# A change to a kernel

A Trainium2 kernel in raw Bass. Each change is traced through the code before it is run; then its result is given, and at the end why.

## The inputs

From the reference program:

~~~python
kernel_name = 'mk_perceiver_d2_seqx_r4_6d7c9e'
~~~

The reference program's inputs, by name, type and shape:

~~~text
x: float32 [1, 128, 256]
ctx_1024: float32 [1, 12544, 256]
mask_BxSxS2_ff1: float32 [1, 128, 12544]
L0_xattn_Wq: float32 [256, 256]
L0_xattn_bq: float32 [256]
L0_xattn_Wk: float32 [256, 256]
L0_xattn_bk: float32 [256]
L0_xattn_Wv: float32 [256, 256]
L0_xattn_bv: float32 [256]
L0_attn_ln1_w: float32 [256]
L0_attn_ln1_b: float32 [256]
L0_attn_q_w: float32 [64, 256]
L0_attn_q_b: float32 [64]
L0_attn_k_w: float32 [64, 256]
L0_attn_k_b: float32 [64]
L0_attn_v_w: float32 [256, 256]
L0_attn_v_b: float32 [256]
L0_attn_o_w: float32 [256, 256]
L0_attn_o_b: float32 [256]
L0_attn_ln2_w: float32 [256]
L0_attn_ln2_b: float32 [256]
L0_attn_f1_w: float32 [1024, 256]
L0_attn_f1_b: float32 [1024]
L0_attn_f2_w: float32 [256, 1024]
L0_attn_f2_b: float32 [256]
L0_ffn_w_gate: float32 [1024, 256]
L0_ffn_w_up: float32 [1024, 256]
L0_ffn_w_down: float32 [256, 1024]
L1_xattn_Wq: float32 [256, 256]
L1_xattn_bq: float32 [256]
L1_xattn_Wk: float32 [256, 256]
L1_xattn_bk: float32 [256]
L1_xattn_Wv: float32 [256, 256]
L1_xattn_bv: float32 [256]
L1_xattn_Wo: float32 [256, 256]
L1_xattn_bo: float32 [256]
L1_attn_time_decay: float32 [256]
L1_attn_time_first: float32 [256]
L1_attn_time_mix: float32 [256]
L1_attn_combined_mix: float32 [256]
L1_attn_Wk: float32 [256, 256]
L1_attn_Wv: float32 [256, 256]
L1_attn_Wr: float32 [256, 256]
L1_attn_Wo: float32 [256, 256]
L1_ffn_w1: float32 [1024, 256]
L1_ffn_conv_w: float32 [1024, 1, 3]
L1_ffn_conv_b: float32 [1024]
L1_ffn_w2: float32 [256, 1024]
~~~

## The kernel

This version passes the check below. Parts that the changes do not touch are left out, as marked.

~~~python
from contextlib import ExitStack
import concourse.bass as bass
from concourse import mybir
ALU = mybir.AluOpType
ACT = mybir.ActivationFunctionType
F32 = mybir.dt.float32
BF16 = mybir.dt.bfloat16
AX_X = mybir.AxisListType.X
P = 128
D = 256
DC = D // P
H = 16
HD = D // H
# ... lines 14 to 17 left out
GT = 8
GK = GT * P
NG = -(-NB // GT)
HALF = GK // 2
VW = 32
FF = 1024
# ... lines 24 to 26 left out
ROUND = 12582912.0
MASK_SCALE = 1e-4
LN_EPS = 1e-5
BLOCKS = 2 * NG
SPLIT = 4
LONE_FROM = 2
def perceiver(nc, a, out):
    with ExitStack() as ctx:
        def sb(name, shape, dt=F32):
            return ctx.enter_context(nc.sbuf_tensor(name, shape, dt))
        signals = {}
        def sig(name):
            if name not in signals:
                signals[name] = ctx.enter_context(nc.semaphore(name))
            return signals[name]
        ps_scores = ctx.enter_context(nc.psum_tensor("ps_scores", [P, 4, 512], F32))
        ps_max = ctx.enter_context(nc.psum_tensor("ps_max", [P, 2, 512], F32))
        ps_proj = ctx.enter_context(nc.psum_tensor("ps_proj", [P, 512], F32))
        ps_out = ctx.enter_context(nc.psum_tensor("ps_out", [P, 512], F32))
        ctx_t = [sb(f"ctx_t{b}", [P, GT, DC, P]) for b in range(3)]
        masks = sb("masks", [P, 4 * GK])
        mask_n = [masks[:, GK * b:GK * (b + 1)] for b in range(2)]
        mask_t = [masks[:, GK * (2 + b):GK * (3 + b)] for b in range(2)]
        k_full = [sb(f"k_full{b}", [P, DC, GK]) for b in range(3)]
        k_high = [sb(f"k_high{b}", [P, DC, GK], BF16) for b in range(2)]
        values = [sb(f"values{b}", [P, GT, H, VW]) for b in range(2)]
        probs = sb("probs", [P, 4, 8 * P])
        q_pad = sb("q_pad", [P, DC, 2 * P])
        q_high = sb("q_high", [P, DC, 2, P], BF16)
# ... lines 56 to 66 stand in the diff
        ident16 = sb("ident16", [P, P], BF16)
        causal = sb("causal", [P, P])
        ones = sb("ones", [P, P])
        minus16 = sb("minus16", [P, P], BF16)
        wq = [sb(f"wq{l}", [P, DC, D]) for l in range(2)]
        wk = [sb(f"wk{l}", [P, DC, D]) for l in range(2)]
        wv = [sb(f"wv{l}", [P, DC, D]) for l in range(2)]
        wo = sb("wo", [P, DC, D])
        bq = [sb(f"bq{l}", [P, D]) for l in range(2)]
# ... lines 76 to 88 left out
        def cut(r, sizes):
            at, got = 0, []
# ... lines 91 to 116 left out
        def w_stage(n):
            at = 2 * FF * n if n < 3 else 4 * DC * D + 2 * FF * (n - 3)
            return room_w[:, at:at + 2 * FF]
        PIECE = 512
        PIECES = 2 * FF // PIECE
# ... lines 122 to 134 stand in the diff
            return NB * (m // NG) + GT * (m % NG)
        def halves(m):
            return -(-size(m) // 4)
        def key_units(m):
            return DC * halves(m)
        def value_units(m):
            return -(-size(m) // 2)
# ... lines 142 to 155 left out
        def stage(m, t=0):
            return m + max(0, min(m - NG, 2)) + int(is_split(m) and t >= SPLIT)
        def in_stage(m, t):
            return t - SPLIT if is_split(m) and t >= SPLIT else t
# ... lines 160 to 162 left out
        def tiles_to(s):
            m, first = block_of(s)
            return tile0(m) + (SPLIT if first else size(m))
        def ends_stage(m, t):
            return t == size(m) - 1 or is_split(m) and t == SPLIT - 1
        STAGES_OF = ((0, NG), (NG, BLOCKS + 2))
        CHAINS = {(NG, SPLIT - 2): NG + 1, (NG, 5): NG + 2, (NG + 1, 0): NG + 3}
        def chained(m, t):
            if (m, t) in CHAINS:
                return CHAINS[m, t]
            if m == NG or m % NG + 1 == NG:
                return None
            return stage(m + 1) if t == (CHAIN_AT if size(m + 1) == GT else LONE_FROM) else None
        def rowed(m, t):
            return stage(m, SPLIT) if is_split(m) and t == SPLIT - 1 else stage(m + 1) if t == ROWS_AT and m % NG + 1 < NG else None
# ... lines 178 to 189 left out
        def max_of(m, j):
            if halves(m) == 1:
# ... lines 192 to 202 stand in the diff
            l, n = divmod(m, NG)
            own, now, ahead = (0, 0, 0), (0, 0, 0), (0, 0, 0)
# ... lines 205 to 207 left out
            elif m == NG + 1:
                own = (2, 0, 0) if t == 0 else own
                now = ((0, 0, 2), (2, 0, 2), (2, 2, 2), (2, 2, 2), (2, 2, 2), (2, 0, 2), (2, 2, 0), (0, 0, 0))[t]
            elif m == 0:
                now = (2, 2, 2) if 0 < t < 3 else (2, 0, 2) if t < CHAIN_AT else (2, 0, 0) if t == CHAIN_AT else now
            elif n + 1 < NG and size(m + 1) < GT:
                now = ((2, 0, 2), (2, 0, 2), (2, 0, 0))[t] if t < 3 else now
            elif n + 1 < NG and t <= CHAIN_AT:
                now = (2, 0, 2 if t < CHAIN_AT else 0)
            if n + 2 < NG and m != NG:
                ahead = (0, 0, 2) if t == CHAIN_AT else (2, 0, 2) if t > CHAIN_AT else ahead
            return own, now, ahead
# ... lines 220 to 227 stand in the diff
                return "w_read", 1
            return None
        for l in range(2):
            done = {NG * l: (2 * H, H)[l]}
            read = {bank: maxima0(NG * l) + (2 * H, H)[l] for bank in range(2)}
# ... lines 233 to 238 left out
            for m in range(NG * l, NG * (l + 1)):
                for t in range(size(m)):
                    counts = count_at(m, t)
                    MAXIMA[m, t] = []
                    for k in range(3):
# ... lines 244 to 248 left out
                        for to, count in zip((m, m + 1, m + 2), counts):
                            at = done.get(to, 0)
# ... lines 251 to 274 left out
        def turn_bank(m, t):
            return ps_proj[:, :] if lone(m, t) else ps_max[:, TURN_BANK[m, t], :]
# ... lines 277 to 313 left out
        def _(sp):
            def need(name, value):
                if value > 0:
                    sp.wait_ge(sig(name), value)
            def row(dst, name, n, said):
                sp.dma_start(dst, a[name].rearrange("(o n) -> o n", o=1).to_broadcast([P, n])).then_inc(sig(said), 16)
            def col(dst, name):
                sp.dma_start(dst, a[name]).then_inc(sig("consts"), 16)
            def load_ctx(m):
                need("v_ready", values0(m - 2))
                need("k_ready", keys0(m - 2))
                first = GT * (m % NG)
                sp.dma_start(ctx_t[m % 3][:, 0:size(m), :, :], a["ctx_t"][:, first:first + size(m)]).then_inc(sig(f"ctx_loaded{m % 3}"), 16)
            def load_first_ctx(half):
                at = slice(4 * half, 4 * (half + 1))
                sp.dma_start(ctx_t[0][:, at, :, :], a["ctx_t"][:, at]).then_inc(sig(f"first_ctx{half}"), 16)
            def load_mask_n(m):
                need("max_free", maxima0(m - 1))
                first = GT * m
                sp.dma_start(three(mask_n[m % 2], GT)[:, 0:size(m), :], a["mask_n"][:, first:first + size(m)]).then_inc(sig(f"mask_n_loaded{m % 2}"), 16)
            def load_mask_t(m):
                need("scores_biased", tile0(m - 1))
                need("bias_added", 2 * tile0(m - 1))
                first = GT * m
                sp.dma_start(three(mask_t[m % 2], GT)[:, 0:size(m), :],
                             a["mask_t"][:, first:first + size(m)].rearrange("p t o q -> p (t o) q")).then_inc(sig(f"mask_t_loaded{m % 2}"), 16)
# ... lines 340 to 404 left out
        def _(pool):
            def need(name, value):
                if value > 0:
                    pool.wait_ge(sig(name), value)
            nc.gpsimd.memset(ident[:, :], 0.0).then_inc(sig("pool_fill"), 1)
            nc.gpsimd.memset(ident16[:, :], 0.0).then_inc(sig("pool_fill"), 1)
            nc.gpsimd.memset(causal[:, :], 1.0).then_inc(sig("pool_fill"), 1)
            pool.wait_ge(sig("pool_fill"), 3)
            for t in (ident, ident16):
                nc.gpsimd.affine_select(out=t[:, :], in_=t[:, :], compare_op=ALU.not_equal, fill=1.0, base=0,
# ... lines 415 to 422 stand in the diff
            pool.wait_ge(sig("values_filled"), 2)
            for b in range(2):
                nc.gpsimd.memset(values[b][:, :, :, HD:HD + 1], 1.0).then_inc(sig("values_filled"), 1)
            def bias(m, part):
# ... lines 427 to 429 left out
                nc.gpsimd.tensor_scalar(t, t, 1.0, 10000.0, ALU.subtract, ALU.mult).then_inc(sig("bias_t"), 1)
            def ternary(i):
                n, step, piece = i // (3 * PIECES), i // PIECES % 3, i % PIECES
                cols = slice(PIECE * piece, PIECE * (piece + 1))
# ... lines 434 to 438 left out
                if step == 0:
                    ins = nc.gpsimd.tensor_scalar(w, w, w_scale[:, n:n + 1], -1.0, ALU.mult, ALU.max)
                elif step == 1:
                    ins = nc.gpsimd.tensor_scalar(w, w, 1.0, ROUND, ALU.min, ALU.add)
                else:
                    ins = nc.gpsimd.tensor_scalar(tern[n][:, cols], w, ROUND, None, ALU.subtract)
                ins.then_inc(sig("tern_rounded"), 1)
            def high(m, c):
                pool.wait_ge(sig("k_copied"), keys0(m) + halves(m) * (c + 1))
                need("max_ready", maxima0(m - 1))
                keys = slice(0, P * size(m))
                nc.gpsimd.tensor_copy(k_high[m % 2][:, c, keys], k_full[m % 3][:, c, keys]).then_inc(sig("k_high"), 1)
            def add_bias(m, t):
                T = tile0(m) + t
                for k in range(2):
                    pool.wait_ge(sig("scores_copied"), 2 * T + k + 1)
                    if k == 0 and t in (0, 4):
                        pool.wait_ge(sig("bias_t"), 2 * m + 1 + (t > 0))
# ... lines 457 to 471 stand in the diff
                nc.gpsimd.tensor_copy(k_high[0][:, 0, cols], k_full[0][:, 0, cols]).then_inc(sig("first_high"), 1)
            high(0, 1)
            for part in range(2):
                bias(0, part)
# ... lines 476 to 483 stand in the diff
                    if l == 0 and not lone(m, t):
# ... lines 485 to 500 stand in the diff
                            pool.wait_ge(sig("down_ready"), 1)
                        c, k = FC // 2 + m - TAPS_AT, t // 2
# ... lines 503 to 510 stand in the diff
                            if (k, c) == (NG, 0):
                                pool.wait_ge(sig("ln1_applied"), 1)
# ... lines 513 to 529 left out
        def _(act):
            def need(name, value):
                if value > 0:
                    act.wait_ge(sig(name), value)
# ... lines 534 to 556 left out
            def keys_out(m, j, bank=ps_proj):
# ... lines 558 to 562 left out
                nc.scalar.activation(k_full[m % 3][:, oc, half_cols(m, half)], bank[:, 0:width(m)], ACT.Identity,
                                     bias=bk[m // NG][:, oc:oc + 1]).then_inc(sig("k_copied"), 1)
            def values_out(m, u, bank=ps_proj):
                act.wait_ge(sig("v_ready"), values0(m) + u + 1)
                at = tiles_of(u)
                if m > 1:
# ... lines 569 to 586 stand in the diff
                need("pv_done", T - 1)
                for k in range(2):
                    nc.scalar.copy(prob(T, 1)[:, 512 * k:512 * (k + 1)], ps_scores[:, 2 + k, :]).then_inc(sig("scores_copied"), 1)
            def exp_in_place(m, t, half):
                T = tile0(m) + t
                if lone(m, t):
                    act.wait_ge(sig("last_biased"), 2 * lone_at(m, t) + 2 - half)
                else:
                    act.wait_ge(sig(("scores_biased", "bias_added")[half]), (T + 1, 2 * T + 2)[half])
                nc.scalar.activation(prob(T, half), prob(T, half), ACT.Exp).then_inc(sig(f"exp_done{half}"), 1)
            def exp_scores(m, t, half):
                T = tile0(m) + t
# ... lines 599 to 610 stand in the diff
                if keys_at(m, t):
                    keys_out(*keys_at(m, t))
# ... lines 613 to 618 left out
            for l in range(2):
# ... lines 620 to 641 left out
                        if u in (7, 8):
                            abs_sum(u - 7)
# ... lines 644 to 656 stand in the diff
                            projected(m, t)
                        elif l == 0:
# ... lines 659 to 665 stand in the diff
                            exp_in_place(m, t, 1)
                        else:
                            exp_scores(m, t, int(lone(m, t)))
# ... lines 669 to 676 stand in the diff
                    between_out(0)
# ... lines 678 to 682 left out
                    nc.scalar.activation(feat_e, feat_e, ACT.Exp).then_inc(sig("feat_exp"), 1)
# ... lines 684 to 720 left out
            nc.scalar.activation(kk, kk, ACT.Exp).then_inc(sig("k_exp"), 1)
            act.wait_ge(sig("krv_ready"), 2)
            nc.scalar.activation(num, ps_scores[:, 2, 0:D], ACT.Exp, scale=-1.0).then_inc(sig("r_exp"), 1)
            for first in (2 * D, 0):
                act.wait_ge(sig("exponents"), 1 + int(first == 0))
                nc.scalar.activation(ee[:, first:first + 2 * D], dd[:, first:first + 2 * D], ACT.Exp).then_inc(sig("exps"), 1)
# ... lines 727 to 749 left out
        def _(dve):
            links = [0]
            def link(ins):
                links[0] += 1
                ins.then_inc(sig("dve_link"), 1)
                dve.wait_ge(sig("dve_link"), links[0])
            def note(ins):
                links[0] += 1
                ins.then_inc(sig("dve_link"), 1)
            def out_(ins, name, value=1):
                ins.then_inc(sig(name), 1)
                dve.wait_ge(sig(name), value)
            def need(name, value):
                if value > 0:
                    dve.wait_ge(sig(name), value)
            v = nc.vector
            def ln(k, src, dst, then):
# ... lines 767 to 770 left out
                ins = v.tensor_scalar(dst, src, stat[:, 6:7], stat[:, 10:11], ALU.subtract, ALU.mult)
# ... lines 772 to 778 left out
            def ln_quant(k, src, dst, wn, at, name):
                link(v.bn_stats(stat[:, 0:6], src))
                ins = v.bn_aggr(stat[:, 6:8], stat[:, 0:6])
                ins.then_inc(sig("ln_var"), 1)
# ... lines 783 to 786 left out
                dve.wait_ge(sig("dve_link"), links[0])
# ... lines 788 to 793 left out
                for n, w in enumerate(wn):
                    v.tensor_scalar(stat[:, at + n:at + n + 1], stat[:, 33:34], w_inv[:, w:w + 1], None, ALU.mult).then_inc(sig("scales_made"), 1)
# ... lines 796 to 800 left out
            def quant_halves(src, dst, w, at, arrived, name):
# ... lines 802 to 804 left out
                dve.wait_ge(sig("dve_link"), links[0])
# ... lines 806 to 808 left out
                for half in range(2):
                    cols = slice(512 * half, 512 * (half + 1))
                    rounded(src(half), tmp_big(FF)[:, cols], dst[:, cols]).then_inc(sig(name), 1)
                note(v.tensor_scalar(stat[:, at:at + 1], stat[:, 13:14], 1.0 / 127.0, w_inv[:, w:w + 1], ALU.mult, ALU.mult))
                dve.wait_ge(sig("dve_link"), links[0])
            def tmp_big(width):
                return probs[:, 0, 0:width]
            def maximum(m, j):
# ... lines 817 to 821 left out
                if m < NG:
# ... lines 823 to 825 left out
                    ins = v.tensor_tensor_reduce(unread[:, j % 2, 0:width(m)], max_bank(m, j)[:, 0:width(m)], mask_n[m % 2][:, half_cols(m, half)],
                                                 1.0, -3e38, ALU.add, ALU.max, tile_max[:, h, half:half + 1])
                else:
                    ins = v.tensor_reduce(tile_max[:, h, half:half + 1], max_bank(m, j)[:, 0:width(m)], AX_X, ALU.max)
                ins.then_inc(sig("max_free"), 1)
# ... lines 831 to 837 left out
            def chain(m):
                c = sig("max_chain")
                of, first = block_of(m)
                one = first or halves(of) == 1
                dve.wait_ge(sig("max_free"), maxima0(of) + (H if one else 2 * H))
                ins = v.tensor_reduce(block_max[:, :], tile_max[:, :, 0:1] if one else tile_max[:, :, :], AX_X, ALU.max)
                if m < NG:
                    link(ins)
                    ins = v.scalar_tensor_tensor(out=block_max[:, :], in0=block_max[:, :], scalar=1 / MASK_SCALE,
# ... lines 847 to 857 stand in the diff
                out_(v.tensor_scalar(w_mean[:, cols], sums, 1.0 / (FF * D), 1e-5, ALU.mult, ALU.max), "w_read", 1 + cols.start // 3)
                link(v.reciprocal(w_scale[:, cols], w_mean[:, cols]))
                out_(v.tensor_copy(w_inv[:, cols], w_mean[:, cols]), "w_scaled", 1 + cols.start // 3)
# ... lines 861 to 864 left out
            def late_ternary(n):
                w = w_stage(n)
# ... lines 867 to 877 stand in the diff
                    dve.wait_ge(sig("bias_t"), 2 * m + 1 + (t > 0))
                dve.wait_ge(sig("scores_ready"), 2 * T + 1)
                need("pv_done", T - 1)
                v.tensor_tensor(prob(T, 0).rearrange("p (h q) -> p h q", h=8),
                                ps_scores[:, 0:2, :].rearrange("p a (h q) -> p (a h) q", q=P),
                                three(mask_t[m % 2], GT)[:, t, :].unsqueeze(1).to_broadcast([P, 8, P]),
# ... lines 884 to 890 left out
            def bias_last(m, t):
                T = tile0(m) + t
                dve.wait_ge(sig("bias_t"), 2 * m + 1 + (t >= 4))
                need("pv_done", T - 1)
                for half in (1, 0):
                    dve.wait_ge(sig("scores_ready"), 2 * T + 1 + half)
                    v.tensor_tensor(prob(T, half).rearrange("p (h q) -> p h q", h=8),
                                    scores_in(m, t, half).rearrange("p a (h q) -> p (a h) q", q=P),
# ... lines 899 to 905 stand in the diff
            dve.wait_ge(sig("x_loaded"), 16)
            hd = lambda t: t.rearrange("p (h d) -> p h d", h=H)
            for l in range(2):
# ... lines 909 to 915 left out
                qz5 = qz.rearrange("p (y e z d) -> p y e z d", y=2, z=2, d=HD)
                for zz in range(2):
                    def of_half(x):
                        return x.rearrange("p (e z d) -> p e z d", z=2, d=HD)[:, :, zz, :]
                    if l == 0:
                        ins = v.tensor_scalar(qz5[:, zz, :, zz, :], of_half(qf), HD ** -0.5, None, ALU.mult)
                    else:
# ... lines 923 to 930 stand in the diff
                        maximum(0, j)
                else:
                    for i in range(H // 2):
# ... lines 934 to 938 left out
                for n in range(NG):
                    m = NG * l + n
                    for t in range(size(m)):
# ... lines 942 to 945 left out
                        if l == 0 and lone(m, t):
# ... lines 947 to 954 stand in the diff
                            dve.wait_ge(sig("consts"), 16 * 10)
                            dve.wait_ge(sig("vectors"), 16 * 5 * DC)
                            note(v.tensor_tensor(xs[0][:, :], xs[0][:, :], bv[:, :], ALU.add))
                            dve.wait_ge(sig("q_bias1"), 16)
                            v.tensor_scalar(bq[1][:, :], bq[1][:, :], HD ** -0.5, None, ALU.mult).then_inc(sig("q_bias_scaled"), 1)
# ... lines 960 to 965 left out
                        if (m, t) == (0, WEIGHTS_AT):
                            weight_scales(turn_bank(m, t)[:, 0:3], slice(0, 3), "w_sums")
                        for k, j in behind_weighing:
                            maximum(k, j)
                        if chained(m, t):
                            chain(chained(m, t))
                        if m + 2 < NG and t in (4, 5):
# ... lines 973 to 981 stand in the diff
                else:
                    link(ins)
                if l == 0:
# ... lines 985 to 1020 left out
                    def gated(half):
                        cols = slice(512 * half, 512 * (half + 1))
# ... lines 1023 to 1033 left out
            dve.wait_ge(sig("dve_link"), links[0])
# ... lines 1035 to 1047 left out
            for c in range(DC):
# ... lines 1049 to 1054 left out
                ins = v.scalar_tensor_tensor(out=xm3[:, c, :], in0=(before, after)[c], scalar=c_mix[:, c:c + 1], in1=xm3[:, c, :],
                                             op0=ALU.mult, op1=ALU.add)
                ins.then_inc(sig("xm_ready"), 1)
# ... lines 1058 to 1064 left out
            dve.wait_ge(sig("dve_link"), links[0])
# ... lines 1066 to 1068 left out
            v.tensor_tensor(d4[:, 3], kk3, pm3[:, :, 1:P + 1], ALU.subtract).then_inc(sig("exponents"), 1)
# ... lines 1070 to 1072 left out
            v.tensor_tensor(d4[:, 1], uk3, three(den), ALU.subtract).then_inc(sig("exponents"), 1)
# ... lines 1074 to 1082 left out
            dve.wait_ge(sig("dve_link"), links[0])
# ... lines 1084 to 1089 left out
            v.reciprocal(three(den)[:, 0, :], three(den)[:, 0, :]).then_inc(sig("den_inverse"), 1)
# ... lines 1091 to 1100 left out
            for half in range(2):
                dve.wait_ge(sig("w1_ready"), half + 1)
                v.tensor_tensor(hp[:, 4 * half:4 * half + 4, 1:P + 1], ps_scores[:, half, :].rearrange("p (c t) -> p c t", t=P),
                                step_row.unsqueeze(1).to_broadcast([P, 4, P]), ALU.mult).then_inc(sig("hidden_ready"), 1)
# ... lines 1105 to 1120 left out
        def _(pe):
            mm, tr = nc.tensor.matmul, nc.tensor.transpose
            def need(name, value):
                if value > 0:
                    pe.wait_ge(sig(name), value)
# ... lines 1126 to 1139 left out
            def values_whole(m, u, bank):
                l, at = m // NG, tiles_of(u)
# ... lines 1142 to 1158 left out
            def values_in(m, u, bank=ps_proj):
                l, at = m // NG, tiles_of(u)
# ... lines 1161 to 1185 left out
            def product(m, j, bank):
                c, half, zz, g = max_of(m, j)
                rows = slice(32 * g, 32 * (g + 1))
                mm(bank[:, 0:width(m)], q_high[rows, c, zz, :],
                   k_high[m % 2][rows, c, half_cols(m, half)], start=True, stop=True).then_inc(sig("max_ready"), 1)
            def maximum(m, j):
                J = maxima0(m) + j
                if m == 0 and j in (0, H // 2):
                    pe.wait_ge(sig("first_high"), 1 + j // (H // 2))
# ... lines 1195 to 1215 left out
            def scores(m, t):
                T = tile0(m) + t
                if in_stage(m, t) == 0:
                    pe.wait_ge(sig("max_copied"), stage(m, t) + 1)
# ... lines 1220 to 1228 left out
                elif m > NG or t > 0:
                    pe.wait_ge(sig("exp_done0"), T - int(spare(m, t)))
                    pe.wait_ge(sig("exp_done1"), T)
                banks = [scores_in(m, t, g // 2)[:, g % 2, :] for g in range(4)]
                for g in range(4):
                    rows = slice(32 * g, 32 * (g + 1))
                    mm(banks[g], minus16[rows, :], max_rows[stage(m, t) % 2][rows, :], start=True, stop=True)
                for c in range(DC):
                    for g in range(4):
                        rows = slice(32 * g, 32 * (g + 1))
                        last = mm(banks[g][:, D * c:D * (c + 1)], k_full[m % 3][rows, c, P * t:P * (t + 1)],
                                  q_pad[rows, c, :], start=False, stop=True, skip_group_check=True)
                        if c == DC - 1 and g % 2 == 1:
                            last.then_inc(sig("scores_ready"), 1)
            def weigh(m, t):
                T = tile0(m) + t
                if t == 0:
# ... lines 1246 to 1284 stand in the diff
                    return
                if lone(m, t):
# ... lines 1287 to 1304 stand in the diff
                    pe.wait_ge(sig(read_by[0][0]), read_by[0][1])
                read_by[0] = then
            def projections(m, t):
                if keys_at(m, t):
                    k, j = keys_at(m, t)
                    proj_free(("k_copied", keys0(k) + j + 1))
# ... lines 1311 to 1340 left out
            for l in range(2):
# ... lines 1342 to 1374 left out
                else:
                    for i in range(H // 2):
                        pair_maximum(NG, i)
                        if i in BESIDE_AT:
                            beside_in(BESIDE_AT.index(i))
                    beside_read(1)
# ... lines 1381 to 1387 stand in the diff
                    for j in range(FIRST_AHEAD):
                        maximum(1, j)
                    pe.wait_ge(sig("k_copied"), 7)
                for n in range(NG):
                    m = NG * l + n
                    for t in range(size(m)):
# ... lines 1394 to 1404 left out
                        if (m, t) == LATE_AT:
                            proj_free(("w_scaled", 2))
                            pe.wait_ge(sig("late_sums"), 2)
                            mm(ps_proj[:, 0:2], ones[:, :], w_sum[:, 3:5], start=True, stop=True).then_inc(sig("late_w_sums"), 1)
# ... lines 1409 to 1412 left out
                            maximum(k, j)
                if l == 0:
# ... lines 1415 to 1429 stand in the diff
                    turn_apart(xn).then_inc(sig("turned"), 1)
                    pe.wait_ge(sig("turned_copied"), 2)
# ... lines 1432 to 1435 left out
                    for n in range(2):
                        last = tr(ps_max[0:FEAT, 0, P * n:P * (n + 1)], feat[:, FEAT * n:FEAT * (n + 1)], ident[:, :])
                    last.then_inc(sig("feat_turned"), 1)
                    pe.wait_ge(sig("feat_t_ready"), 1)
                    mm(ps_proj[:, 0:P], feat_t[0:FEAT, P:2 * P], feat_t[0:FEAT, 0:P], start=True, stop=True).then_inc(sig("att_ready"), 1)
                    pe.wait_ge(sig("att_masked"), 1)
                    pe.wait_ge(sig("v_one"), 1)
                    mm(ps_proj[:, 0:D + 1], att, vone[:, 0:D + 1], start=True, stop=True).then_inc(sig("num_ready"), 1)
# ... lines 1444 to 1480 left out
                    for half in range(2):
                        pe.wait_ge(sig("hq_made"), half + 1)
                        for c in range(4):
                            at = 512 * half + P * c
# ... lines 1485 to 1514 left out
            mm(ps_proj[:, 0:D], three(num)[:, 1, :], w_kvro[:, 3, 1, :], start=False, stop=True).then_inc(sig("rwkv_ready"), 1)
# ... lines 1516 to 1521 left out
            tr(ps_proj[:, 0:P], stat[:, 24:25].to_broadcast([P, P]), ident[:, :]).then_inc(sig("step_rows"), 1)
# ... lines 1523 to 1554 left out
def laid_out(inputs):
    import numpy as np
    def cols(w):
# ... lines 1558 to 1604 left out
~~~

## The check

Each version is built for the chip and then run in the instruction-level simulator with its race detector on. The run must end, and the outputs must be finite and agree with the reference within bounds. A version can fail by a data race, a semaphore race, a deadlock, NaN or inf, wrong values, a read of memory that it has not written, or a refusal by the build. The simulator fills memory that was never written with NaN and refuses most reads of bytes that still belong to an earlier tile.

## Change 1, to the kernel above

~~~diff
--- before.py
+++ after.py
@@ -56,11 +56,11 @@
         unread = sb("unread", [P, 2, HALF], BF16)
         tile_max = sb("tile_max", [P, H, 2])
         block_max = sb("block_max", [P, H])
-        max_wide = [sb(f"max_wide{b}", [P, 4, 4, 32], BF16) for b in range(2)]
+        max_of_head = [sb(f"max_of_head{b}", [P, H], BF16) for b in range(2)]
         max_rows = [sb(f"max_rows{b}", [P, 4 * P], BF16) for b in range(2)]
-        max_step = [sb(f"max_step{b}", [P, H]) for b in range(2)]
-        decay = [sb(f"decay{b}", [P, H]) for b in range(2)]
-        out_t = sb("out_t", [P, 512])
+        max_step = sb("max_step", [P, 4 * P])
+        decay = sb("decay", [P, 4 * P])
+        out_t = decay
         acc = sb("acc", [P, H, HD + 1])
         rden = sb("rden", [P, H])
         ident = sb("ident", [P, P])
@@ -122,13 +122,11 @@
         TERN_AT = (1, 2, 5, 7)
         def prob(T, half):
             return probs[:, (2 * T + half) % 4, :]
-        HEADS = [[8 * c + 2 * g + z for c in range(2) for g in (2 * half, 2 * half + 1) for z in range(2)] for half in range(2)]
+        HEADS = [[8 * c + 2 * g + z for z in range(2) for c in range(2) for g in (2 * half, 2 * half + 1)] for half in range(2)]
         def place(h):
             return 4 * (h % 8 // 2 % 2) + 2 * (h // 8) + h % 2
         def run_max(m):
-            return max_wide[m % 2][:, :, :, 0:1].rearrange("p (c z) g o -> p c g (z o)", c=DC)
-        def by_head(x):
-            return x[:, :].rearrange("p (c g z) -> p c g z", c=DC, z=2)
+            return max_of_head[m % 2][:, :]
         def size(m):
             return min(GT, NB - GT * (m % NG))
         def tile0(m):
@@ -192,11 +190,13 @@
                 return j // 8, 0, j // 4 % 2, j % 4
             c, half, zz, g = j // 16, j // 8 % 2, j // 4 % 2, j % 4
             return (half, c, zz, g) if is_split(m) else (c, half, zz, g)
-        def sums_turned_in(m, t):
-            return in_stage(m, t) == SUMS_AT and stage(m, t) > STAGES_OF[m // NG][0]
+        def decayed_in(m, t):
+            return in_stage(m, t) == 0 and stage(m, t) > STAGES_OF[m // NG][0]
+        def decays(s):
+            return s - int(s > NG)
         def before_mask(m, t, count):
             return count if m >= NG or m == 0 and count_at(m, t)[1][1] else min(count, 1)
-        SUMS_AT, WEIGHTS_AT = 1, 2
+        WEIGHTS_AT = 2
         CHAIN_AT, ROWS_AT = 6, 7
         FIRST_AHEAD = 2
         def count_at(m, t):
@@ -220,8 +220,6 @@
         MAXIMA, MAX_BANK, MAX_AFTER = {}, {}, {}
         TURN_BANK, TURN_AFTER, BEHIND_TURN = {}, {}, {}
         def turns_in(m, t):
-            if sums_turned_in(m, t):
-                return "acc_added", stage(m, t)
             if rowed(m, t):
                 return "max_copied", rowed(m, t) + 1
             if (m, t) == (0, WEIGHTS_AT):
@@ -415,8 +413,6 @@
                                         pattern=[[-1, P]], channel_multiplier=1).then_inc(sig("idents"), 1)
             nc.gpsimd.affine_select(out=causal[:, :], in_=causal[:, :], compare_op=ALU.is_ge, fill=0.0, base=0,
                                     pattern=[[1, P]], channel_multiplier=-1).then_inc(sig("idents"), 1)
-            for b in range(2):
-                nc.gpsimd.memset(max_wide[b][:, :, :, :], 0.0).then_inc(sig("wide_filled"), 1)
             pool.wait_ge(sig("xn_ready"), 1)
             for b in range(2):
                 nc.gpsimd.memset(values[b][:, :, :, HD:VW], 0.0).then_inc(sig("values_filled"), 1)
@@ -457,15 +453,10 @@
                     p = prob(T, 1)[:, 512 * k:512 * (k + 1)].rearrange("p (h q) -> p h q", h=4)
                     nc.gpsimd.tensor_tensor(p, p, three(mask_t[m % 2], GT)[:, t, :].unsqueeze(1).to_broadcast([P, 4, P]),
                                             ALU.add).then_inc(sig("bias_added"), 1)
-            def max_change(m):
-                pool.wait_ge(sig("max_chain"), 2 * m + 2)
-                need("decay_ready", m - 1)
-                nc.gpsimd.tensor_tensor(by_head(max_step[m % 2]), run_max(m - 1), run_max(m), ALU.subtract).then_inc(sig("max_changes"), 1)
-            def decay_sums(m):
-                pool.wait_ge(sig("decay_ready"), m + 1)
-                need("acc_added", m)
-                nc.gpsimd.tensor_tensor(acc[:, :, :], acc[:, :, :], decay[m % 2][:, :].unsqueeze(2).to_broadcast([P, H, HD + 1]),
-                                        ALU.mult).then_inc(sig("acc_decayed"), 1)
+            def max_change(s):
+                pool.wait_ge(sig("max_copied"), s + 1)
+                need("decay_ready", 3 * (decays(s) - 1))
+                nc.gpsimd.tensor_tensor(max_step[:, :], max_rows[(s - 1) % 2][:, :], max_rows[s % 2][:, :], ALU.subtract).then_inc(sig("max_changes"), 1)
             for half in range(2):
                 cols = slice(HALF * half, HALF * (half + 1))
                 pool.wait_ge(sig("k_copied"), half + 1)
@@ -476,8 +467,6 @@
             high(1, 0)
             for m in range(BLOCKS):
                 l, n = divmod(m, NG)
-                if n == 0:
-                    max_change(m)
                 if m == 0:
                     high(1, 1)
                 for t in range(size(m)):
@@ -485,16 +474,14 @@
                         add_bias(m, t)
                     if t == 0 and 2 <= m + 1 < BLOCKS and m + 1 not in (NG, NG + 1) and size(m + 1) == GT:
                         high(m + 1, 1)
-                    if in_stage(m, t) == 0 and stage(m, t) > STAGES_OF[l][0]:
-                        decay_sums(stage(m, t) - 1)
                     if 0 < m <= 9 and t in TERN_AT:
                         ternary(4 * (m - 1) + TERN_AT.index(t))
                     if t == 3 and m + 2 < BLOCKS and m + 2 not in (NG, NG + 1):
                         high(m + 2, 0)
                         if size(m + 2) < GT:
                             high(m + 2, 1)
-                    if chained(m, t):
-                        max_change(chained(m, t))
+                    if rowed(m, t):
+                        max_change(rowed(m, t))
                     if TAPS_AT <= m < TAPS_AT + FC // 2 and t in (1, 3, 5):
                         if m == TAPS_AT and t == 1:
                             pool.wait_ge(sig("consts"), 16 * 10)
@@ -503,8 +490,6 @@
                         nc.gpsimd.tensor_scalar(tap(c, k), ident[:, :], conv_w[:, c, k:k + 1], None, ALU.mult).then_inc(sig("taps"), 1)
                     if m + 1 == NG - 1 and t == 4:
                         bias(m + 1, 0)
-                if n == NG - 1:
-                    decay_sums(stage(m, size(m) - 1))
                 if m == NG - 1:
                     for k in (NG, NG + 1):
                         for c in range(DC):
@@ -569,18 +554,20 @@
                     act.wait_ge(sig("pv_done"), tile0(m - 2) + min(at.stop, size(m - 2)))
                 nc.scalar.copy(values[m % 2][:, at, :, 0:HD],
                                bank[:, 0:D * (at.stop - at.start)].rearrange("p (t h d) -> p t h d", h=H, d=HD)).then_inc(sig("v_copied"), 1)
-            def max_out(m):
-                act.wait_ge(sig("max_changes"), m + 1)
-                need("acc_decayed", m - 1)
-                nc.scalar.activation(decay[m % 2][:, :], max_step[m % 2][:, :], ACT.Exp).then_inc(sig("decay_ready"), 1)
-            def rows_out(m, bank=ps_proj[:, :].bitcast(BF16)[:, 0:4 * P]):
+            def decay_out(s):
+                act.wait_ge(sig("max_changes"), decays(s))
+                need("acc_decayed", decays(s) - 1)
+                for to, of, cols in ((slice(0, P), slice(0, P), slice(0, D)), (slice(0, 64), slice(64, P), slice(D, 2 * D)),
+                                     (slice(64, P), slice(0, 64), slice(D, 2 * D))):
+                    nc.scalar.activation(decay[to, cols], max_step[of, cols], ACT.Exp).then_inc(sig("decay_ready"), 1)
+            def rows_out(m, bank=ps_proj[:, :]):
                 act.wait_ge(sig("max_turned"), m + 1)
                 if m > 1:
                     act.wait_ge(sig("scores_ready"), 2 * tiles_to(m - 2))
+                    act.wait_ge(sig("max_changes"), decays(m - 1))
                 nc.scalar.copy(max_rows[m % 2][:, :], bank).then_inc(sig("max_copied"), 1)
             def sums_out(m):
                 act.wait_ge(sig("pv_done"), tiles_to(m))
-                need("sums_turned", m)
                 nc.scalar.copy(out_t[:, :], ps_out[:, :]).then_inc(sig("sums_copied"), 1)
             def copy_second(T):
                 act.wait_ge(sig("scores_ready"), 2 * T + 2)
@@ -599,12 +586,9 @@
                 act.wait_ge(sig("scores_ready"), 2 * T + half + 1)
                 need("pv_done", T - 1)
                 nc.scalar.activation(prob(T, half), scores_in(m, t, half).rearrange("p a n -> p (a n)"), ACT.Exp).then_inc(sig(f"exp_done{half}"), 1)
-            def stage_sums(m, t):
-                if in_stage(m, t) == 0 and stage(m, t) > STAGES_OF[m // NG][0]:
-                    sums_out(stage(m, t) - 1)
             def lent_out(m, t):
-                if m >= NG:
-                    stage_sums(m, t)
+                if decayed_in(m, t):
+                    decay_out(stage(m, t))
                 if rowed(m, t):
                     rows_out(rowed(m, t), turn_bank(m, t))
             def projected(m, t):
@@ -644,13 +628,11 @@
                 rows_out(NG * l)
                 if l == 0:
                     first_out(len(FIRST) - 1)
-                max_out(NG * l)
                 for n in range(NG):
                     m = NG * l + n
                     for t in range(size(m)):
                         T = tile0(m) + t
                         if l == 0 and lone(m, t):
-                            stage_sums(m, t)
                             exp_in_place(m, t, 1)
                             exp_in_place(m, t, 0)
                             lent_out(m, t)
@@ -659,7 +641,6 @@
                             copy_second(T)
                             if T == 0:
                                 abs_sum(2)
-                            stage_sums(m, t)
                             lent_out(m, t)
                             exp_in_place(m, t, 0)
                             projected(m, t)
@@ -669,8 +650,6 @@
                             exp_scores(m, t, 1 - int(lone(m, t)))
                             lent_out(m, t)
                             projected(m, t)
-                        if rowed(m, t):
-                            max_out(rowed(m, t))
                 sums_out(STAGES_OF[l][1] - 1)
                 if l == 0:
                     root_table()
@@ -847,11 +826,8 @@
                                                  in1=mask_shift.to_broadcast([P, H]), op0=ALU.mult, op1=ALU.add)
                 ins.then_inc(c, 1)
                 dve.wait_ge(c, 2 * m + 1)
-                if m < 2:
-                    dve.wait_ge(sig("wide_filled"), 2)
                 need("max_turned", m - 1)
-                need("max_changes", m)
-                v.tensor_tensor(run_max(m), by_head(block_max), run_max(m - 1), ALU.max).then_inc(c, 1)
+                v.tensor_tensor(run_max(m), block_max[:, :], run_max(m - 1), ALU.max).then_inc(c, 1)
                 dve.wait_ge(c, 2 * m + 2)
             def weight_scales(sums, cols, ready):
                 dve.wait_ge(sig(ready), 1)
@@ -867,11 +843,18 @@
                 link(v.tensor_scalar(w, w, w_scale[:, n:n + 1], -1.0, ALU.mult, ALU.max))
                 link(v.tensor_scalar(w, w, 1.0, ROUND, ALU.min, ALU.add))
                 v.tensor_scalar(tern[n][:, :], w, ROUND, None, ALU.subtract).then_inc(sig("late_ternary"), 1)
-            def add_sums(m, bank=ps_proj):
-                dve.wait_ge(sig("acc_decayed"), m + 1)
-                dve.wait_ge(sig("sums_turned"), m + 1)
-                v.tensor_tensor(acc[:, :, :], acc[:, :, :], bank[:, :].rearrange("p (h w) -> p h w", h=H)[:, :, 0:HD + 1],
-                                ALU.add).then_inc(sig("acc_added"), 1)
+            def decay_sums(s):
+                dve.wait_ge(sig("decay_ready"), 3 * decays(s))
+                dve.wait_ge(sig("pv_done"), tiles_to(s - 1))
+                v.tensor_tensor(ps_out[:, :], ps_out[:, :], decay[:, :], ALU.mult).then_inc(sig("acc_decayed"), 1)
+            def take_sums(l):
+                dve.wait_ge(sig("sums_turned"), l + 1)
+                for at, g0, n in ((0, 0, 4), (2 * P, 2, 2), (2 * P + 64, 0, 2)):
+                    h = H // 2 * (at > 0) + 2 * g0
+                    to = acc[:, h:h + 2 * n, :].rearrange("p (g z) w -> p z g w", z=2)
+                    sums = ps_proj[:, 2 * P * (at > 0):2 * P * (at > 0) + 2 * P].rearrange("p (z j w) -> p z j w", z=2, j=4)
+                    note(v.tensor_copy(to, sums[:, :, at % P // 32:at % P // 32 + n, 0:HD + 1]))
+                dve.wait_ge(sig("dve_link"), links[0])
             def bias_first(m, t):
                 T = tile0(m) + t
                 if t in (0, 4):
@@ -899,7 +882,7 @@
                                     three(mask_t[m % 2], GT)[:, t, :].unsqueeze(1).to_broadcast([P, 8, P]),
                                     ALU.add).then_inc(sig("last_biased"), 1)
             out_(v.memset(ones[:, :], 1.0), "ones_set")
-            link(v.memset(minus16[:, :], -1.0))
+            link(v.memset(minus16[:, :], -1.0 / 32))
             link(v.memset(ln_eps, LN_EPS))
             link(v.memset(mask_shift, -1 / MASK_SCALE))
             link(v.memset(ln_eps2, LN_EPS * LN_EPS))
@@ -923,8 +906,6 @@
                         ins = v.scalar_tensor_tensor(out=qz5[:, zz, :, zz, :], in0=of_half(ps_proj[:, 0:D]), scalar=HD ** -0.5,
                                                      in1=of_half(bq[1][:, :]), op0=ALU.mult, op1=ALU.add)
                     ins.then_inc(sig("qz_ready"), 1)
-                dve.wait_ge(sig("wide_filled"), 2)
-                v.memset(acc[:, :, :], 0.0)
                 link(v.memset(run_max(NG * l - 1), -1e30))
                 if l == 0:
                     for j in range(2 * H):
@@ -947,8 +928,8 @@
                             bias_last(m, t)
                         elif l == 0:
                             bias_first(m, t)
-                        if sums_turned_in(m, t):
-                            add_sums(stage(m, t) - 1, turn_bank(m, t))
+                        if decayed_in(m, t):
+                            decay_sums(stage(m, t))
                         for k, j in behind_scores[early:]:
                             maximum(k, j)
                         if (m, t) == (BIAS_AT, 2):
@@ -973,9 +954,10 @@
                             mask_bias(m + 1, t - 4)
                         for k, j in ahead:
                             maximum(k, j)
-                add_sums(STAGES_OF[l][1] - 1)
-                dve.wait_ge(sig("acc_added"), STAGES_OF[l][1])
-                link(v.reciprocal(rden[:, :], acc[:, :, HD]))
+                take_sums(l)
+                ins = v.reciprocal(rden[:, :], acc[:, :, HD])
+                ins.then_inc(sig("sums_taken"), 1)
+                dve.wait_ge(sig("sums_taken"), l + 1)
                 ins = v.tensor_tensor(hd(xn[:, :] if l else probs[:, 1, 0:D]), acc[:, :, 0:HD], rden[:, :].unsqueeze(2).to_broadcast([P, H, HD]), ALU.mult)
                 if l == 1:
                     out_(ins, "ov_ready")
@@ -1246,39 +1228,35 @@
                     pe.wait_ge(sig("v_copied"), values0(m + 1))
                     if m == 0:
                         pe.wait_ge(sig("k_copied"), 8)
-                if in_stage(m, t) == 0:
-                    need("sums_copied", stage(m, t))
+                if decayed_in(m, t):
+                    pe.wait_ge(sig("acc_decayed"), decays(stage(m, t)))
+                elif t == 0:
+                    need("sums_copied", m // NG)
                 first = int(lone(m, t))
                 for half in (first, 1 - first):
                     if half == first or m < NG or lone(m, t):
                         pe.wait_ge(sig(f"exp_done{half}"), T + 1)
                     for j, h in enumerate(HEADS[half]):
-                        g, c, o = h % 4, h // 4, place(h)
+                        g, c, o = (h // 2 + 2 * (h // 8)) % 4, 2 * (h // 8) + h % 2, place(h)
                         last = mm(ps_out[VW * g:VW * (g + 1), P * c:P * (c + 1)], values[m % 2][:, t, h, :],
-                                  prob(T, half)[:, P * o:P * (o + 1)], start=(in_stage(m, t) == 0 and half == first and j < 4), stop=ends_stage(m, t),
+                                  prob(T, half)[:, P * o:P * (o + 1)], start=(t == 0 and m % NG == 0 and half == first and j < 4), stop=True,
                                   skip_group_check=True)
                     if m < NG and lone(m, t) and half == first:
                         proj_free(None)
                         mm(ps_proj[0:32, 0:P], ident[:, 0:32], ident[:, :], start=True, stop=True)
                 last.then_inc(sig("pv_done"), 1)
-            def turn_sums(m, bank=ps_proj):
-                pe.wait_ge(sig("sums_copied"), m + 1)
+            def turn_sums(l):
+                pe.wait_ge(sig("sums_copied"), l + 1)
                 for c in range(4):
-                    last = tr(bank[:, P * c:P * (c + 1)], out_t[:, P * c:P * (c + 1)], ident[:, :])
+                    last = tr(ps_proj[:, P * c:P * (c + 1)], out_t[:, P * c:P * (c + 1)], ident[:, :])
                 last.then_inc(sig("sums_turned"), 1)
-            def sums_in_quarters(m, bank):
-                pe.wait_ge(sig("sums_copied"), m + 1)
-                for c in range(4):
-                    for g in range(4):
-                        rows = slice(32 * g, 32 * (g + 1))
-                        last = mm(bank[rows, P * c:P * (c + 1)], out_t[:, P * c + 32 * g:P * c + 32 * (g + 1)], ident[:, :], start=True, stop=True)
-                last.then_inc(sig("sums_turned"), 1)
-            def max_in_quarters(m, bank):
+            def turn_max(m, bank):
                 pe.wait_ge(sig("max_chain"), 2 * m + 2)
                 for r in range(4):
                     for g in range(4):
-                        rows = slice(32 * g, 32 * (g + 1))
-                        last = mm(bank[rows, P * r:P * (r + 1)], max_wide[m % 2][:, r, g, :], ident16[:, :], start=True, stop=True)
+                        h = 8 * (r // 2) + 2 * g + r % 2
+                        last = mm(bank[32 * g:32 * (g + 1), P * r:P * (r + 1)], max_of_head[m % 2][:, h:h + 1].to_broadcast([P, 32]), ident16[:, :],
+                                  start=True, stop=True)
                 last.then_inc(sig("max_turned"), 1)
             def turns(m, t):
                 if not turns_in(m, t):
@@ -1287,18 +1265,11 @@
                     proj_free(turns_in(m, t))
                 else:
                     pe.wait_ge(sig("max_free"), TURN_AFTER[m, t])
-                if sums_turned_in(m, t):
-                    sums_in_quarters(stage(m, t) - 1, turn_bank(m, t))
-                elif rowed(m, t):
-                    max_in_quarters(rowed(m, t), turn_bank(m, t))
+                if rowed(m, t):
+                    turn_max(rowed(m, t), turn_bank(m, t))
                 else:
                     pe.wait_ge(sig("abs_sums"), 3)
                     mm(turn_bank(m, t)[:, 0:3], ones[:, :], w_sum[:, 0:3], start=True, stop=True).then_inc(sig("w_sums"), 1)
-            def turn_max(m, bank=ps_proj):
-                pe.wait_ge(sig("max_chain"), 2 * m + 2)
-                for r in range(4):
-                    last = tr(bank[:, :].bitcast(BF16)[:, P * r:P * (r + 1)], max_wide[m % 2][:, r, :, :].rearrange("p g w -> p (g w)"), ident16[:, :])
-                last.then_inc(sig("max_turned"), 1)
             read_by = [None]
             def proj_free(then):
                 if read_by[0]:
@@ -1381,7 +1352,7 @@
                 read_by[0] = ("max_copied", NG * l + 1)
                 if l == 1:
                     idle_products(1, ps_proj)
-                turn_max(NG * l)
+                turn_max(NG * l, ps_proj)
                 if l == 1:
                     beside_read(2)
                 if l == 0:
@@ -1415,15 +1386,15 @@
                     proj_free(None)
                     idle_products(2, ps_proj)
                 weigh(NG * l + NG - 1, size(NG - 1) - 1)
-                proj_free(("acc_added", STAGES_OF[l][1]))
+                proj_free(("sums_taken", l + 1))
                 if l == 1:
                     idle_products(1, ps_max[:, 1, :])
-                turn_sums(STAGES_OF[l][1] - 1)
+                turn_sums(l)
                 if l == 1:
                     idle_products(1, ps_max[:, 1, :])
                 if l == 0:
                     between_in(0, 1, 2)
-                pe.wait_ge(sig("acc_added"), STAGES_OF[l][1])
+                pe.wait_ge(sig("sums_taken"), l + 1)
                 if l == 0:
                     pe.wait_ge(sig("mid_weights"), 16 * 9)
                     pe.wait_ge(sig("ln1_applied"), 1)
~~~

### Trace

1. Hunks in order.
- Buffers: `max_wide` becomes `max_of_head` [P,H] bf16 x2. `max_step` and `decay` become single [P,512] F32 tiles, and `out_t = decay`.
- `HEADS` is reordered; `run_max` is now flat and `by_head` is gone.
- `sums_turned_in` gives way to `decayed_in` and `decays(s)`; the matching `turns_in` branch goes.
- Pool: the `wide_filled` memsets go. `max_change(s)` works on `max_rows`, and `decay_sums` leaves Pool. The call for each n == 0 is removed, and calls now follow `rowed`.
- ACT: `decay_out` replaces `max_out`. `rows_out` gains a wait on `max_changes`. `sums_out` runs once a layer.
- DVE: `chain` loses two waits, `decay_sums` multiplies `ps_out` in place, `take_sums` is new, and `minus16` becomes -1/32.
- PE: `weigh` has new g, c, start and waits; `turn_sums` runs once a layer; `turn_max` broadcasts one column per head.

2. Space. Per partition, the old tiles are 2048 (`max_wide`) + 128 + 128 + 2048 = 4352 bytes. The new ones are 64 + 2048 + 2048 = 4160. Usage shrinks.

3. Do the new quadrants and start flags clear each other's sums? `HEADS[0]` begins h = 0, 2, 8, 10. With `g = (h // 2 + 2 * (h // 8)) % 4` these give g = 0, 1, 2, 3, so `j < 4` starts each quadrant exactly once. Next h = 1, 3, 9, 11 use c = 1, 1, 3, 3 with start off; their bits are clear, so they overwrite. Half 1 has h = 4, 6, 12, 14 with g = 2, 3, 0, 1, again on unused columns. For a lone tile `first` is 1, and `HEADS[1]` also covers four different quadrants. Later stages accumulate onto the data DVE wrote; the Trainium skill's PSUM page says DVE writes leave has_written bits alone, and the PE has set them. The addressing closes.

4. Does the decay layout match? `turn_max` puts head 8*(r//2)+2g+r%2 at rows 32g, columns P*r. For h < 8 this is the place in `ps_out`, and the first copy moves columns 0:256 unchanged. For h = 8, rows begin at 0 in `max_rows`, while `weigh` uses g = 2, rows 64. `decay_out` writes `decay[64:128, 256:512]` from rows 0:64, and the other half the opposite way. The three activations cover all of `decay`, hence the threshold `3 * decays(s)`.

5. Is the max scaled properly? Each of the 32 rows now holds the same value, and 32 * (-1/32) = -1. Old rows were zero apart from one. The product is unchanged.

6. `take_sums`: offset 0 fills heads 0..7 from j = 0..3. Offset 256 fills heads 12..15 from j = 0..1, and offset 320 fills 8..11 from j = 2..3. These match g for h = 12, 14 and 8, 10. The reciprocal follows a wait on `links[0]`; the division of `acc` follows a wait on `sums_taken`.

7. Is `ps_out` or the aliased `decay` raced? DVE waits `pv_done >= tiles_to(s - 1)` before multiplying; PE waits `acc_decayed >= decays(s)` before the next product. `sums_out` waits the last `pv_done`, which follows that wait, so DVE has read `decay` before ACT writes it as `out_t`. At layer 1, m = NG, t = 0 waits `sums_copied >= 1`. These orders close.

8. `max_of_head` reuse: `need("max_turned", m - 1)` protects the slot of stage m-2. Pool no longer reads this buffer, so the dropped `max_changes` wait is no loss. Pool's reader has moved to `max_rows`, which must be protected in `rows_out`.

9. That protection is `act.wait_ge(sig("max_changes"), decays(m - 1))` in `rows_out(m)`, m > 1. The counter rises only in `max_change`, now called only at `if rowed(m, t): max_change(rowed(m, t))`. Layer 0 trips: `rowed(0, 7)` = 1, `rowed(1, 7)` = 2, up to `rowed(NG-2, 7)` = NG-1. In block NG-1 the condition `m % NG + 1 < NG` fails. Layer 0 thus yields NG-1 increments. Early: `rows_out(2)` waits for decays(1) = 1, supplied by change 1. This works.

10. Layer 1 starts with `rows_out(NG * l)` = `rows_out(NG)`, which waits for decays(NG-1) = NG-1. Available: NG-1. It passes. No `max_change(NG)` exists, since the n == 0 call is deleted and `rowed` never returns NG.

11. Next is stage NG+1. Is it really reached? `is_split` is in omitted lines, but `CHAINS = {(NG, SPLIT - 2): NG + 1, ...}` and `STAGES_OF[1]` ending at BLOCKS+2 show that block NG is split. At (NG, 3), `rowed` returns `stage(NG, SPLIT)` = NG+1, and `lent_out` calls `rows_out(NG + 1, ...)`.

12. That call waits for `max_changes >= decays(NG)`. From `return s - int(s > NG)`, decays(NG) = NG - 0 = NG. The count stands at NG-1. Can the missing increment come first? Change number NG is `max_change(NG + 1)`, the only next one in Pool's order. It begins `pool.wait_ge(sig("max_copied"), s + 1)`, that is NG+2. Stages 0..NG have raised `max_copied` to NG+1, and increment NG+2 is on the very copy in `rows_out(NG + 1)` that stands behind the ACT wait. ACT waits on Pool and Pool waits on ACT.

13. Does another instruction raise either semaphore? `max_copied` is incremented only in `rows_out` among the printed lines, and `turns_in` uses stage + 1 for the same count, which agrees. `max_changes` has just one producer. With concrete NG = 10: nine changes are done, ACT needs 10, and Pool needs `max_copied` 12 while it is 11. `decays` is right for stages that have a decay (s = 9 gives 9, s = 11 gives 10), but at s = 10, where there is none, it counts one too many.

14. Does a fault come earlier? Layer 0's waits progress: `max_change(s)` needs `decay_ready` of the previous stage, emitted by ACT at that block's t = 0, before its rows at t = 7. DVE's `decay_sums` follows its bias for the tile, so ACT can reach `lent_out`. The DVE multiply takes one PSUM and one SBUF input, and Pool's subtraction is SBUF only; both are legal.

15. Ranking: the cycle at stage NG+1 is certain on every schedule, since it is a matter of counts. Layouts, starts and the bank orders show no earlier fault. The forecast is a deadlock in the first block of layer 1, with ACT held at `rows_out(NG + 1)` and Pool at `max_change(NG + 1)`.

Verdict before the run: it deadlocks (chance of passing: 4 in 100).

### Result

The version deadlocked.

~~~text
DeadlockException: Deadlock detected!
simulate(): machine quiescent with 17 timeline(s) still parked — deadlock:
  Core 0: ACT waits for PL, PL waits for ACT.
  Core 0: ACT is stuck at I-2249 (TensorCopy, kernel.py:568): max_changes (Sem146) is 12 and must be >= 13. PL I-837 (TensorTensor, kernel.py:459) would add 1, but comes 1 instruction after I-836, where PL is stuck; 13 more instructions would add to i
~~~

## Trying a fix

Steps 9 to 13 already found this fault. ACT's `max_changes` stands at 12 and must reach 13, so NG is 13: `rows_out(NG + 1)` asks for `decays(NG)`. Pool's next addition, `max_change(NG + 1)`, waits for that copy. The repair must make `decays(NG)` equal 12.

~~~diff
--- before.py
+++ after.py
@@ -194,5 +194,5 @@
             return in_stage(m, t) == 0 and stage(m, t) > STAGES_OF[m // NG][0]
         def decays(s):
-            return s - int(s > NG)
+            return s - int(s >= NG)
         def before_mask(m, t, count):
             return count if m >= NG or m == 0 and count_at(m, t)[1][1] else min(count, 1)
~~~

Stage NG has no change, so the count through it is NG - 1, already reached by ACT's wait. The rows overwritten there are those of stage NG - 1, last read by that same change. Every other printed caller passes stages other than NG and keeps its number. No space is added. The risk is a fault later in layer 1 that the deadlock hid, such as an order over left-out key schedules; the traced orders make a pass more likely. Chance of passing: 80 in 100.

The patched version passed the check.

The run bears out that the count `decays(NG)` gave to the wait in `rows_out(NG + 1)` was one too high, and that the deadlock hid no other fault the check can see; the patched version was not run on a chip. The patch cures the fault and gives up nothing of the change. The forecast's "last read by that same change" holds for Pool only: PE's `scores` also reads `max_rows`, and the `scores_ready` wait in `rows_out` covers it. The attempt's "must" is too strict: the argument in `rows_out` could be mended instead of `decays`.

## Why change 1 failed

A wait for at least a count can pass only if enough increments exist that do not depend on the waiting instruction; here the arithmetic of the code shows that they do not. Before the change the call at `n == 0`, together with the calls at `chained(m, t)`, gave every stage its own `max_change`, so `need("max_changes", m)` in `chain` matched the stage number. Pool then read `max_wide`, and `max_rows` needed only `scores_ready`. A chip would hang too, since neither wait can ever be met; not run there.

The trace in hindsight. Step 12 decided it, on the counts of steps 9 and 10. Step 13's "NG = 10" is an assumed value, because `NG = -(-NB // GT)` is printed but the line that sets `NB` is left out; the message's counts give 13. Step 11 inferred the split of block NG from `CHAINS` and `STAGES_OF`, with `is_split` left out; the place where ACT stopped fits that reading. The layout, start-flag and `ps_out` steps agree with the patched version, which passes and keeps those lines.

To carry over. When a change makes one stage skip an increment and maps stage numbers to counts by a helper, evaluate the helper at the skipped stage itself for every caller, including those that pass `m - 1`, and check that the awaited increment does not depend on the waiting instruction.
